# Feed-forward stage: final tile's layer-norm scale and shift moved to the vector engine, and the weight-splitting schedule on that engine rearranged

A Trainium2 kernel in raw Bass, reviewed for correctness before it was run.

## The reference

~~~python
import numpy as np
import jax
import jax.numpy as jnp
def _softmax(x, axis=-1):
    return jax.nn.softmax(x, axis=axis)
def _gelu(x):
    return jax.nn.gelu(x, approximate=True)
def _silu(x):
    return jax.nn.silu(x)
def _sigmoid(x):
    return jax.nn.sigmoid(x)
def _layernorm(x, axis=-1, eps=1e-5):
    m = jnp.mean(x, axis=axis, keepdims=True)
    v = jnp.var(x, axis=axis, keepdims=True)
    return (x - m) / jnp.sqrt(v + eps)
def _scatter_add(tgt, idx, src, axis=0):
    return tgt.at[idx].add(src)
def _segment_sum(src, seg, n):
    return jax.ops.segment_sum(src, seg, n)
kernel_name = 'mk_conv_seq_d1_conv_nhwc512_91566b'
def setup_inputs(seed: int = 0):
    np.random.seed(seed)
    _w = jnp.asarray
    def _rec_inputs():
        import jax
        import jax.numpy as jnp
        _gk = jax.random.key(seed)
        x = -0.0005847 + 1 * jax.random.normal(jax.random.fold_in(_gk, 1), (8, 30, 30, 512), jnp.float32)
        return x
    x = _rec_inputs()
    def _L0_conv_setup():
        import jax, jax.numpy as jnp
        import numpy as np
        B, GH, GW, D = (8, 30, 30, 512)
        NH, FF = (8, 2048)
        DK = D // NH
        LN_EPS = 1e-05
        def _spatial_indices(H, W):
            hs = np.arange(H * W) // W
            ws = np.arange(H * W) % W
            dh = hs[None, :] - hs[:, None]
            dw = ws[None, :] - ws[:, None]
            dist = np.sqrt(dh.astype(np.float64) ** 2 + dw.astype(np.float64) ** 2)
            dist_idx = np.minimum(dist.astype(np.int64), 59)
            angle = np.arctan2(dh.astype(np.float64), dw.astype(np.float64)) + np.pi
            dir_idx = (angle / (2.0 * np.pi) * 16.0).astype(np.int64) % 16
            dir_idx = np.where((dh == 0) & (dw == 0), 0, dir_idx)
            return (jnp.asarray(dist_idx), jnp.asarray(dir_idx))
        def _layer_norm(x, g, b):
            m = jnp.mean(x, axis=-1, keepdims=True)
            v = jnp.mean(jnp.square(x - m), axis=-1, keepdims=True)
            return (x - m) * jax.lax.rsqrt(v + LN_EPS) * g + b
        key = jax.random.key(seed)
        ks = jax.random.split(key, 16)
        s = 0.02
        return {'x': jax.random.normal(ks[0], (B, GH, GW, D), dtype=jnp.float32), 'w_q': jax.random.normal(ks[1], (D, D), dtype=jnp.float32) * s, 'b_q': jnp.zeros((D,), jnp.float32), 'w_k': jax.random.normal(ks[2], (D, D), dtype=jnp.float32) * s, 'b_k': jnp.zeros((D,), jnp.float32), 'w_v': jax.random.normal(ks[3], (D, D), dtype=jnp.float32) * s, 'b_v': jnp.zeros((D,), jnp.float32), 'w_o': jax.random.normal(ks[4], (D, D), dtype=jnp.float32) * s, 'b_o': jnp.zeros((D,), jnp.float32), 'dist_bias': jax.random.normal(ks[5], (60, NH), dtype=jnp.float32) * s, 'dir_bias': jax.random.normal(ks[6], (16, NH), dtype=jnp.float32) * s, 'ln1_g': jnp.ones((D,), jnp.float32), 'ln1_b': jnp.zeros((D,), jnp.float32), 'w1': jax.random.normal(ks[7], (D, FF), dtype=jnp.float32) * s, 'b1': jnp.zeros((FF,), jnp.float32), 'w2': jax.random.normal(ks[8], (FF, D), dtype=jnp.float32) * s, 'b2': jnp.zeros((D,), jnp.float32), 'ln2_g': jnp.ones((D,), jnp.float32), 'ln2_b': jnp.zeros((D,), jnp.float32)}
    _L0_conv_all = _L0_conv_setup()
    _L0_conv_in = {k: v for k, v in _L0_conv_all.items() if k in ('w_q', 'b_q', 'w_k', 'b_k', 'w_v', 'b_v', 'w_o', 'b_o', 'dist_bias', 'dir_bias', 'ln1_g', 'ln1_b', 'w1', 'b1', 'w2', 'b2', 'ln2_g', 'ln2_b', )}
    del _L0_conv_all
    return {
        "x": x,
        "L0_conv_w_q": _L0_conv_in["w_q"],
        "L0_conv_b_q": _L0_conv_in["b_q"],
        "L0_conv_w_k": _L0_conv_in["w_k"],
        "L0_conv_b_k": _L0_conv_in["b_k"],
        "L0_conv_w_v": _L0_conv_in["w_v"],
        "L0_conv_b_v": _L0_conv_in["b_v"],
        "L0_conv_w_o": _L0_conv_in["w_o"],
        "L0_conv_b_o": _L0_conv_in["b_o"],
        "L0_conv_dist_bias": _L0_conv_in["dist_bias"],
        "L0_conv_dir_bias": _L0_conv_in["dir_bias"],
        "L0_conv_ln1_g": _L0_conv_in["ln1_g"],
        "L0_conv_ln1_b": _L0_conv_in["ln1_b"],
        "L0_conv_w1": _L0_conv_in["w1"],
        "L0_conv_b1": _L0_conv_in["b1"],
        "L0_conv_w2": _L0_conv_in["w2"],
        "L0_conv_b2": _L0_conv_in["b2"],
        "L0_conv_ln2_g": _L0_conv_in["ln2_g"],
        "L0_conv_ln2_b": _L0_conv_in["ln2_b"],
    }
def reference(x, L0_conv_w_q, L0_conv_b_q, L0_conv_w_k, L0_conv_b_k, L0_conv_w_v, L0_conv_b_v, L0_conv_w_o, L0_conv_b_o, L0_conv_dist_bias, L0_conv_dir_bias, L0_conv_ln1_g, L0_conv_ln1_b, L0_conv_w1, L0_conv_b1, L0_conv_w2, L0_conv_b2, L0_conv_ln2_g, L0_conv_ln2_b):
    import jax
    import jax.numpy as jnp
    def _L0_conv_ref(x, w_q, b_q, w_k, b_k, w_v, b_v, w_o, b_o, dist_bias, dir_bias, ln1_g, ln1_b, w1, b1, w2, b2, ln2_g, ln2_b):
        import jax, jax.numpy as jnp
        import numpy as np
        B, GH, GW, D = (8, 30, 30, 512)
        NH, FF = (8, 2048)
        DK = D // NH
        LN_EPS = 1e-05
        def _spatial_indices(H, W):
            hs = np.arange(H * W) // W
            ws = np.arange(H * W) % W
            dh = hs[None, :] - hs[:, None]
            dw = ws[None, :] - ws[:, None]
            dist = np.sqrt(dh.astype(np.float64) ** 2 + dw.astype(np.float64) ** 2)
            dist_idx = np.minimum(dist.astype(np.int64), 59)
            angle = np.arctan2(dh.astype(np.float64), dw.astype(np.float64)) + np.pi
            dir_idx = (angle / (2.0 * np.pi) * 16.0).astype(np.int64) % 16
            dir_idx = np.where((dh == 0) & (dw == 0), 0, dir_idx)
            return (jnp.asarray(dist_idx), jnp.asarray(dir_idx))
        def _layer_norm(x, g, b):
            m = jnp.mean(x, axis=-1, keepdims=True)
            v = jnp.mean(jnp.square(x - m), axis=-1, keepdims=True)
            return (x - m) * jax.lax.rsqrt(v + LN_EPS) * g + b
        Bsz, H, W, d = x.shape
        S = H * W
        x_seq = x.reshape(Bsz, S, d)
        def heads(y):
            return y.reshape(Bsz, S, NH, DK).transpose(0, 2, 1, 3)
        q = heads(x_seq @ w_q + b_q)
        k = heads(x_seq @ w_k + b_k)
        v = heads(x_seq @ w_v + b_v)
        dist_idx, dir_idx = _spatial_indices(H, W)
        bias = (dist_bias[dist_idx] + dir_bias[dir_idx]).transpose(2, 0, 1)
        scores = jnp.einsum('bhid,bhjd->bhij', q, k) / jnp.sqrt(jnp.float32(DK))
        attn = jax.nn.softmax(scores + bias[None], axis=-1)
        ctx = jnp.einsum('bhij,bhjd->bhid', attn, v)
        ctx = ctx.transpose(0, 2, 1, 3).reshape(Bsz, S, d)
        attn_out = _layer_norm(ctx @ w_o + b_o + x_seq, ln1_g, ln1_b)
        h = jax.nn.gelu(attn_out @ w1 + b1, approximate=False)
        ff = h @ w2 + b2
        out = _layer_norm(ff + attn_out, ln2_g, ln2_b)
        return out.reshape(Bsz, H, W, d)
    def _gn(v, G=32, eps=1e-5):
        B_, H_, W_, C_ = v.shape
        g = v.reshape(B_, H_, W_, G, C_ // G)
        m = jnp.mean(g, axis=(1, 2, 4), keepdims=True)
        s = jnp.var(g, axis=(1, 2, 4), keepdims=True)
        return ((g - m) / jnp.sqrt(s + eps)).reshape(v.shape)
    def _ln_c(v, eps=1e-6):
        m = jnp.mean(v, axis=-1, keepdims=True)
        s = jnp.var(v, axis=-1, keepdims=True)
        return (v - m) / jnp.sqrt(s + eps)
    def _ln_t(v, eps=1e-5):
        m = jnp.mean(v, axis=-1, keepdims=True)
        s = jnp.var(v, axis=-1, keepdims=True)
        return (v - m) / jnp.sqrt(s + eps)
    def _to_tokens(v):
        B_, H_, W_, C_ = v.shape
        return v.reshape(B_, H_ * W_, C_)
    def _from_tokens(t, like):
        return t.reshape(like.shape)
    x = _L0_conv_ref(x, L0_conv_w_q, L0_conv_b_q, L0_conv_w_k, L0_conv_b_k, L0_conv_w_v, L0_conv_b_v, L0_conv_w_o, L0_conv_b_o, L0_conv_dist_bias, L0_conv_dir_bias, L0_conv_ln1_g, L0_conv_ln1_b, L0_conv_w1, L0_conv_b1, L0_conv_w2, L0_conv_b2, L0_conv_ln2_g, L0_conv_ln2_b)
    return x
_drawn_inputs = setup_inputs
def setup_inputs(seed=0):
    import zlib
    import numpy as np
    out = dict(_drawn_inputs(seed))
    spreads = {'L0_conv_b_q': (0.0, 0.8),
     'L0_conv_b_k': (0.0, 2.0),
     'L0_conv_b_v': (0.0, 0.329),
     'L0_conv_b_o': (0.0, 0.1),
     'L0_conv_ln1_g': (1.0, 0.2),
     'L0_conv_ln1_b': (0.0, 0.1),
     'L0_conv_b1': (0.0, 0.1),
     'L0_conv_b2': (0.0, 0.1),
     'L0_conv_ln2_g': (1.0, 0.2),
     'L0_conv_ln2_b': (0.0, 0.1)}
    factors = {'L0_conv_w_q': 8.0,
     'L0_conv_w_k': 8.0,
     'L0_conv_w_v': 7.861,
     'L0_conv_dist_bias': 8.0,
     'L0_conv_dir_bias': 8.0}
    for name, (base, spread) in spreads.items():
        noise = np.random.default_rng([zlib.crc32(name.encode()), seed]).standard_normal(out[name].shape)
        drawn = base * np.exp(spread * noise) if base else spread * noise
        out[name] = jnp.asarray(drawn.astype(out[name].dtype))
    for name, factor in factors.items():
        out[name] = (out[name] * factor).astype(out[name].dtype)
    return out
~~~

## The kernel before

This version passed the check below.

Parts that the change does not touch are left out, as marked.

~~~python
from contextlib import ExitStack
import concourse.bass as bass
from concourse import mybir
F32 = mybir.dt.float32
F32R = mybir.dt.float32r
I32 = mybir.dt.int32
ALU = mybir.AluOpType
ACT = mybir.ActivationFunctionType
P = 128
IMAGES, GRID, D = 8, 30, 512
S = GRID * GRID
NH = 8
DK = D // NH
FF = 2048
KC = D // P
PAIRS = NH // 2
FC = FF // P
LN_EPS = 1e-5
DISTS, DIRS = 60, 16
ROWS = 4
TILE = ROWS * GRID
TILES = -(-GRID // ROWS)
LAST = S - (TILES - 1) * TILE
SPAD = TILES * TILE
HALF = S // 2
SHIFTS = GRID + ROWS * (TILES - 1) + 2
UROWS, UCOLS = SHIFTS + ROWS - 1, 2 * GRID - 1
WINDOW = SHIFTS * GRID
SCALE = DK ** -0.5
def tile_rows(t):
    return TILE if t < TILES - 1 else LAST
def prepare(nc, dram, x_hi, x_lo, wv, v, k_hi1, q_hi2, ident, spread):
    with ExitStack() as ctx:
        def sb(name, shape, dt=F32):
            return ctx.enter_context(nc.sbuf_tensor(name, shape, dt))
        def sem(name):
            return ctx.enter_context(nc.semaphore(name))
        CH = 413
        NCH = UROWS * UCOLS // CH
# ... lines 40 to 44 left out
        u_ps = ctx.enter_context(nc.psum_tensor("u_ps", [P, 4, 512], F32))
# ... lines 46 to 57 left out
        with nc.Block() as block:
# ... lines 59 to 96 left out
            def _(dve):
                for j in range(NCH):
                    dve.wait_ge(u_ready, j + 1)
                    nc.vector.tensor_copy(u_sb[:, j * CH:(j + 1) * CH], u_ps[0:NH, j % 4, 0:CH]).then_inc(u_copied, 1)
                n = 0
                for i in range(2):
# ... lines 103 to 113 left out
            @block.gpsimd
            def _(pool):
                nc.gpsimd.memset(ident[:, :], 0.0).then_inc(constant_step, 1)
                nc.gpsimd.memset(spread[:, :, :], -1.0).then_inc(constant_step, 1)
                pool.wait_ge(constant_step, 2)
                nc.gpsimd.affine_select(out=ident[:, :], in_=ident[:, :], compare_op=ALU.not_equal, fill=1.0,
                                        base=0, pattern=[[-1, TILE]], channel_multiplier=1).then_inc(constant_step, 1)
                flat = spread[:, :, :].rearrange("p a n -> p (a n)")
                nc.gpsimd.affine_select(out=flat, in_=flat, compare_op=ALU.is_ge, fill=0.0, base=0,
                                        pattern=[[1, SPAD]], channel_multiplier=-TILE).then_inc(constant_step, 1)
                pool.wait_ge(constant_step, 4)
                nc.gpsimd.affine_select(out=flat, in_=flat, compare_op=ALU.is_ge, fill=0.0, base=TILE - 1,
                                        pattern=[[-1, SPAD]], channel_multiplier=TILE)
                for t in range(TILES):
                    nc.gpsimd.memset(v[:, t, :, DK:DK + 1], 1.0)
                nc.gpsimd.memset(q_hi2[:, :, S:SPAD].bitcast(F32), 0.0).then_inc(constant_step, 1)
                pool.wait_ge(constant_step, 5)
                nc.gpsimd.memset(k_hi1[DK:DK + TILES, :, :].bitcast(F32), 1.0)
            @block.tensor
# ... lines 133 to 139 left out
def attention(nc, dram, images, x_hi, x_lo, wv, v, k_hi1, q_hi2, ident, spread):
    with ExitStack() as ctx:
        def sb(name, shape, dt=F32):
            return ctx.enter_context(nc.sbuf_tensor(name, shape, dt))
        def ps(name):
            return ctx.enter_context(nc.psum_tensor(name, [P, 2, 512], F32))
        def sem(name):
            return ctx.enter_context(nc.semaphore(name))
        STEPS = NH * TILES
        RING = 4
# ... lines 150 to 190 left out
        N = None
        FIRST = [[(N, N, N), (N, 0, N), (1, N, N), (2, N, 3), (4, N, N), (5, N, 6), (7, N, N), (N, N, N)],
                 [(N, N, N), (N, N, N), (N, 0, N), (1, N, N), (2, N, 3), (4, N, 5), (6, N, 7), (N, N, N)]]
        FIRST_V = [[], [], [0, 1], [2, 3], [4, 5], [6, 7], [], []]
        TURN_V = 6
        WEIGHED = [[0, 1, 1, 1, 1, 1, 1, 2], [1, 0, 1, 1, 1, 1, 1, 2]]
# ... lines 197 to 201 left out
        def projected(h):
            return h // 2 + 1 if h % 2 == 0 and h // 2 + 1 < PAIRS else None
        def each_image(eng, image):
            with eng.Fori(0, images - 1) as b:
                image(b, True)
# ... lines 207 to 214 left out
        with nc.Block() as block:
# ... lines 216 to 240 left out
            @block.gpsimd
            def _(pool):
                def lower_qk(b, h):
                    s, j, r = h % 2, h // 2 % 2, DK * (h % 2)
                    pool.wait_ge(hi_copied, b * NH + (h + 1))
                    nc.gpsimd.tensor_tensor(q_lom[0:DK, s, 0:S], q_f[r:r + DK, j], q_hi2[r:r + DK, s, 0:S].bitcast(F32),
                                            ALU.subtract).then_inc(q_lo_done, 1)
                    pool.wait_ge(q_lo_done, b * NH + (h + 1))
                    nc.gpsimd.tensor_tensor(k_hilo[DK:P, s], k_f[r:r + DK, j], k_hilo[r:r + DK, s].bitcast(F32),
                                            ALU.subtract).then_inc(lo_split, 1)
                    pool.wait_ge(lo_split, b * NH + (h + 2))
                def lower_x(b, k):
                    pool.wait_ge(x_upper_done, b * KC + (k + 1))
                    nc.gpsimd.tensor_tensor(x_lo[:, k], x_lo[:, k].bitcast(F32), x_hi[:, k].bitcast(F32),
                                            ALU.subtract).then_inc(x_split, 1)
                    pool.wait_ge(x_split, b * KC + (k + 2))
                def image(b, has_next):
                    lower_qk(b, 0)
# ... lines 259 to 329 left out
            def _(dve):
                def take_v(b, t):
                    dve.wait_ge(v_ready, b * TILES + (t + 2))
                    m = tile_rows(t)
                    nc.vector.tensor_tensor(v[0:m, t, :, 0:DK], st[(t // 2 + 1) % 2][0:m, t % 2, :].rearrange("p (h n) -> p h n", n=DK),
                                            bv[0:m, :].rearrange("p (h n) -> p h n", n=DK), ALU.add).then_inc(v_staged, 1)
                def first_max(b, h, t):
                    top = (SHIFTS - ROWS + 1 - ROWS * t) * GRID + GRID - 1
                    for n in range(2):
                        dve.wait_ge(first_ready, b * (2 * STEPS) + (2 * (TILES * h + t) + n + 1))
                        dve.sem_inc(first_seen, 1)
                        nc.vector.tensor_tensor_reduce(s1[0:TILE, n, 0:HALF], s1[0:TILE, n, 0:HALF], window(h, TILE, top)[:, n],
                                                       1.0, -3e38, ALU.add, ALU.max, half_maxima[:, n, t:t + 1]).then_inc(maxed, 1)
                def join_max(b, h):
                    dve.wait_ge(maxed, b * (2 * STEPS) + 2 * TILES * (h + 1))
                    nc.vector.tensor_tensor(maxima[:, :], half_maxima[:, 0], half_maxima[:, 1], ALU.max).then_inc(max_joined, 1)
                def spread_max(b, h):
                    dve.wait_ge(turned, b * NH + (h + 1))
                    a = s1[0:TILES, 0:1, 0:TILE].to_broadcast([TILES, TILES, TILE])
                    nc.vector.tensor_tensor(q_lom[DK:DK + TILES, h % 2, :].rearrange("p (a n) -> p a n", a=TILES),
                                            a, spread[:, :, :], ALU.mult).then_inc(max_spread, 1)
                def add_bias(b, h, t):
                    s, m = TILES * h + t, tile_rows(t)
# ... lines 353 to 356 left out
                    nc.vector.tensor_tensor(halves(probs[0:m, s % RING, :]), st[s % 2][0:m, :, 0:HALF], window(h, m, top),
                                            ALU.add).then_inc(biased, 1)
                dve.wait_ge(small_landed, 48)
                dve.wait_ge(bias_landed, 16 * ROWS)
                def image(b, has_next):
# ... lines 362 to 370 left out
                    for h in range(NH):
                        for t in range(TILES):
# ... lines 373 to 378 left out
                            for i in (after, between):
                                if i is not N:
                                    first_max(b, h + 1, i)
                            if t == TILES - 2 and h + 1 < NH:
                                join_max(b, h + 1)
                each_image(dve, image)
            @block.tensor
            def _(pe):
                def project(b, i, c):
# ... lines 388 to 398 left out
                    for k in range(KC):
                        for w, xs in ((0, x_hi), (0, x_lo), (1, x_hi)):
                            for n in range(2):
                                mm = nc.tensor.matmul(out[:, n, 0:HALF], w_qk[:, i, w, k, :],
                                                      xs[:, k, n * HALF:(n + 1) * HALF],
                                                      start=(k == 0 and w == 0 and xs is x_hi),
                                                      stop=(k == KC - 1 and w == 1))
                    mm.then_inc(qk_ready, 1)
                def project_v(b, t, between):
# ... lines 408 to 414 left out
                    for k in range(KC):
                        for xs, w in ((x_hi, 0), (x_hi, 1), (x_lo, 0)):
                            mm = nc.tensor.matmul(st[(t // 2 + 1) % 2][0:m, t % 2, :], xs[:, k, t * TILE:t * TILE + m], wv[:, w, k],
                                                  start=(k == 0 and xs is x_hi and w == 0),
                                                  stop=(k == KC - 1 and xs is x_lo))
                        if k == KC // 2 - 1 and between:
                            first_scores(b, 0, between[0])
                    mm.then_inc(v_ready, 1)
# ... lines 423 to 459 left out
                def weigh_values(b, h, t, h_next=None, between=None):
# ... lines 461 to 464 left out
                    for n in range(2):
                        mm = nc.tensor.matmul(ct[0:DK + 1, n, 0:HALF], v[0:m, t, h], probs[0:m, i % RING, n * HALF:(n + 1) * HALF],
                                              start=(t == 0), stop=(t == TILES - 1))
                        if n == 0 and between is not N:
                            first_scores(b, h_next, between)
                    mm.then_inc(pv_done, 1)
                def image(b, has_next):
# ... lines 472 to 477 left out
                    for h in range(NH):
                        for t in range(TILES):
                            before, after, between = FIRST[projected(h) is not None][t] if h + 1 < NH else (N, N, N)
                            if t == TILES - 1 and h + 1 < NH:
                                turn_max(b, h + 1)
                            if before is not N:
                                first_scores(b, h + 1, before)
                            scores(b, h, t)
                            late.append((h, t))
                            if t == 0 and projected(h):
                                project(b, 0, projected(h))
                            if after is not N:
                                first_scores(b, h + 1, after)
                            for u in range(WEIGHED[projected(h) is not None][t] if late[1:] else 0):
                                weigh_values(b, *late.pop(0), h + 1, between if not u else N)
                            if t == 1 and projected(h):
                                project(b, 1, projected(h))
                    if has_next:
# ... lines 496 to 500 left out
TOKENS = IMAGES * S
SUB = 120
SUBS = 3
TT = SUB * SUBS
NT = TOKENS // TT
NEWTON = 3
RSQRT_MAGIC = 0x5F3759DF
def feed_forward(nc, dram):
    with ExitStack() as ctx:
        def sb(name, shape, dt=F32):
            return ctx.enter_context(nc.sbuf_tensor(name, shape, dt))
        def ps(name, shape):
            return ctx.enter_context(nc.psum_tensor(name, shape, F32))
        def sem(name):
            return ctx.enter_context(nc.semaphore(name))
        wo = [sb(f"wo_{p}", [P, KC, D], F32R) for p in ("hi", "lo")]
        w1 = [sb(f"w1_{p}", [P, KC, FF], F32R) for p in ("hi", "lo")]
        w2 = [sb(f"w2_{p}", [P, FC, D], F32R) for p in ("hi", "lo")]
        bo_row, g1_row, be1_row, g2_row, be2_row = (sb(n, [SUB, D]) for n in ("bo_row", "g1_row", "be1_row", "g2_row", "be2_row"))
        b1_col = sb("b1_col", [P, FC])
        g1_col = sb("g1_col", [P, KC])
# ... lines 522 to 540 left out
        c_inv = sb("c_inv", [P, 2, TT])
        res = sb("res", [SUB, 2, SUBS, D])
        parts_t = [[sb(f"parts_{p}_{e}", [P, KC, TT], F32R) for p in ("hi", "lo")] for e in range(2)]
        g = sb("g", [P, 2, TT])
# ... lines 545 to 559 left out
        ln_step = sem("ln_step")
        ln_passed = sem("ln_passed")
        normed1 = sem("normed1")
        normed2 = sem("normed2")
        turned = sem("turned2")
        turn_staged = sem("turn_staged")
        a_hi = sem("a_hi")
        a_split = sem("a_split")
        h_ready = sem("h_ready")
        g_done = sem("g_done")
        h_hi = sem("h_hi")
        h_split = sem("h_split")
        y_step = sem("y_step")
        y_taken = sem("y_taken")
        scaled = sem("scaled")
        residual_ready = sem("residual_ready")
        out_ready = sem("out_ready")
        out_stored = [sem("out_stored_even"), sem("out_stored_odd")]
        LN_OPS = SUBS * 2 + 3 + 3 * NEWTON
        CONTEXT_AT, OUT_AT, NORM_AT, TURN_AT = 2, 6, 8, 13
        TURNED = [[]] * TURN_AT + [[0, 1, 2], [3]] + [[]] * (FC - TURN_AT - 2)
        TAKEN = [[]] * TURN_AT + [[0, 1], [2, 3]] + [[]] * (FC - TURN_AT - 2)
        def tiles(eng, front, body, tail):
            front(0, 0, 0)
            body(0, 0, 0, False, True)
            with eng.Fori(0, (NT - 2) // 2) as u:
                body(u * 2 + 1, u, 1, True, True)
                body(u * 2 + 2, u + 1, 0, True, True)
            body(NT - 1, (NT - 1) // 2, 1, True, False)
            tail(NT - 1, 1)
        def nothing(*_):
            return None
        with nc.Block() as block:
            @block.sync
            def _(sp):
                def load_context(t, c):
                    if c == 0:
                        sp.wait_ge(a_split, t * KC)
                    sp.wait_ge(ctx_split, t * KC + (c - 1 if c >= 2 else 0))
                    sp.sem_inc(sp_passed, 1)
                    sp.dma_start(c_raw[:, c % 2], dram["ctx"][c * P:(c + 1) * P, bass.ds(t * TT, TT)])\
                      .then_inc(ctx_landed[c % 2], 16)
                    for i in range(2):
                        sp.dma_start(c_inv[i * DK:(i + 1) * DK, c % 2],
                                     dram["inverse"][2 * c + i:2 * c + i + 1, bass.ds(t * TT, TT)].to_broadcast([DK, TT]))\
                          .then_inc(ctx_landed[c % 2], 16)
                def load_x(t, u, e):
                    sp.wait_ge(out_stored[e], u * 16)
                    sp.dma_start(res[:, e], dram["x"][bass.ds(t * TT, TT), :].rearrange("(s p) n -> p s n", p=SUB))\
                      .then_inc(x_landed[e], 16)
                def load_weights(n):
                    name, to, begin, end = weights[n]
                    with sp.Fori(begin, end) as k:
                        sp.dma_start(to[1][:, bass.ds(k, 1)].rearrange("p a n -> p (a n)").bitcast(F32),
                                     dram[name][bass.ds(k * P, P), :]).then_inc(weights_landed[n], 16)
                def front(t, u, e):
                    sp.dma_start(sums[:, :], dram["sums"].rearrange("h (a n) -> (h a) n", a=P // NH)).then_inc(sums_landed, 16)
                    load_weights(0)
                    for row, name in ((bo_row, "b_o"), (g1_row, "ln1_g"), (be1_row, "ln1_b"), (g2_row, "ln2_g"),
                                      (be2_row, "ln2_b"), (b2_row, "b2")):
                        sp.dma_start(row[:, :], dram[name].to_broadcast([SUB, D])).then_inc(rows_landed, 16)
                    for col, name in ((b1_col, "b1"), (g1_col, "ln1_g_col"), (be1_col, "ln1_b_col")):
# ... lines 622 to 633 left out
                    for n in range(3, len(weights)):
                        load_weights(n)
                def store(t, e):
                    sp.wait_ge(out_ready, t + 1)
                    sp.dma_start(dram["out"][bass.ds(t * TT, TT), :].rearrange("(s p) n -> p s n", p=SUB), res[:, e])\
                      .then_inc(out_stored[e], 16)
                def body(t, u, e, has_prev, has_next):
                    if has_next:
                        for c in range(KC):
                            load_context(t + 1, c)
                    if has_prev:
                        store(t - 1, 1 - e)
                    if has_next:
                        load_x(t + 1, u + e, 1 - e)
                tiles(sp, front, body, store)
                sp.wait_ge(out_stored[0], NT // 2 * 16)
                sp.wait_ge(out_stored[1], NT // 2 * 16)
            @block.gpsimd
            def _(pool):
                def divide_context(t, e):
                    for c in range(KC):
                        pool.wait_ge(ctx_landed[c % 2], (t * 2 + (c // 2 + 1)) * 48)
                        nc.gpsimd.tensor_tensor(c_raw[:, c % 2], c_raw[:, c % 2], c_inv[:, c % 2], ALU.mult).then_inc(divided, 1)
                        pool.wait_ge(ctx_hi, t * KC + (c + 1))
                        nc.gpsimd.tensor_tensor(parts_t[e][1][:, c], c_raw[:, c % 2], parts_t[e][0][:, c].bitcast(F32),
                                                ALU.subtract).then_inc(ctx_split, 1)
                def bias_x(u, e):
                    pool.wait_ge(x_landed[e], (u + 1) * 16)
                    for s in range(SUBS):
                        nc.gpsimd.tensor_tensor(res[:, e, s], res[:, e, s], bo_row[:, :], ALU.add).then_inc(x_biased, 1)
                def scale_and_shift(n, e, g_row, b_row, done):
                    for s in range(SUBS):
                        nc.gpsimd.tensor_tensor(res[:, e, s], res[:, e, s], g_row[:, :], ALU.mult).then_inc(scaled, 1)
                    pool.wait_ge(scaled, n * SUBS + SUBS)
                    for s in range(SUBS):
                        i = nc.gpsimd.tensor_tensor(res[:, e, s], res[:, e, s], b_row[:, :], ALU.add)
                    i.then_inc(done, 1)
                def body(t, u, e, has_prev, has_next):
                    if has_next:
                        divide_context(t + 1, 1 - e)
                    if has_prev:
                        pool.wait_ge(normed2, t * SUBS)
                        scale_and_shift(t * 2, 1 - e, g2_row, be2_row, out_ready)
                    if has_next:
                        bias_x(u + e, 1 - e)
                        pool.wait_ge(turned, t * KC + 2 * KC)
                        scale_and_shift(t * 2 + 1, 1 - e, g1_row, be1_row, residual_ready)
                def first(t, u, e):
                    nc.gpsimd.memset(ident[:, :], 0.0).then_inc(ident_set, 1)
                    pool.wait_ge(ident_set, 1)
                    nc.gpsimd.affine_select(out=ident[:, :], in_=ident[:, :], compare_op=ALU.not_equal, fill=1.0,
                                            base=0, pattern=[[-1, SUB]], channel_multiplier=1).then_inc(ident_set, 1)
                    pool.wait_ge(rows_landed, 16 * 9)
                    nc.gpsimd.tensor_tensor(be1_row[:, :], be1_row[:, :], b2_row[:, :], ALU.add).then_inc(rows_added, 1)
                    divide_context(t, e)
                    bias_x(u, e)
                    pool.wait_ge(rows_added, 1)
                    pool.wait_ge(turned, KC)
                    scale_and_shift(0, e, g1_row, be1_row, residual_ready)
                def tail(t, e):
                    pool.wait_ge(normed2, NT * SUBS)
                    scale_and_shift(2 * NT - 1, e, g2_row, be2_row, out_ready)
                tiles(pool, first, body, tail)
            @block.scalar
            def _(act):
                def weights_upper(n):
                    _, to, begin, end = weights[n]
                    act.wait_ge(weights_landed[n], (end - begin) * 16)
                    nc.scalar.activation(to[0][:, begin:end], to[1][:, begin:end].bitcast(F32), ACT.Copy).then_inc(weights_hi, 1)
                def context_upper(t, e, c):
                    act.wait_ge(divided, t * KC + (c + 1))
                    nc.scalar.activation(parts_t[e][0][:, c], c_raw[:, c % 2], ACT.Copy).then_inc(ctx_hi, 1)
                def take_turned(t, e, c):
                    act.wait_ge(turned, t * KC + (c + 1))
                    if c < 2:
                        act.wait_ge(ctx_split, t * KC + KC)
                    else:
                        act.wait_ge(a_split, t * KC + (c - 1))
                    nc.scalar.activation(c_raw[:, c % 2], z_ps[:, c % SUBS, 0:TT], ACT.Identity, bias=be1_col[:, c:c + 1],
                                         scale=g1_col[:, c:c + 1]).then_inc(turn_staged, 1)
                    act.wait_ge(turn_staged, t * KC + (c + 1))
                    nc.scalar.activation(parts_t[e][0][:, c], c_raw[:, c % 2], ACT.Copy).then_inc(a_hi, 1)
                def gelu(t, f):
                    act.wait_ge(h_ready, t * FC + (f + 1))
                    act.wait_ge(h_split, t * FC + (f - 1 if f >= 2 else 0))
                    nc.scalar.activation(g[:, f % 2], h_ps[:, f % 2, 0:TT], ACT.Gelu, bias=b1_col[:, f:f + 1])\
                      .then_inc(g_done, 1)
                    act.wait_ge(y_step, t * FC + (f - 1 if f >= 2 else 0))
                    act.wait_ge(g_done, t * FC + (f + 1))
                    nc.scalar.activation(h_t[0][:, f % 2], g[:, f % 2], ACT.Copy).then_inc(h_hi, 1)
                def front(t, u, e):
                    for n in range(2):
                        weights_upper(n)
# ... lines 727 to 734 left out
                    for c in range(KC):
                        take_turned(t, e, c)
                def body(t, u, e, has_prev, has_next):
                    for f in range(FC):
                        gelu(t, f)
                        if CONTEXT_AT <= f < CONTEXT_AT + KC and has_next:
                            context_upper(t + 1, 1 - e, f - CONTEXT_AT)
                        for c in TAKEN[f] if has_next else ():
                            take_turned(t + 1, 1 - e, c)
                tiles(act, front, body, nothing)
            @block.vector
            def _(dve):
                def then(i, q, n):
                    i.then_inc(ln_step, 1)
                    dve.wait_ge(ln_step, q * LN_OPS + n)
                def moments(q, e, s):
                    then(nc.vector.bn_stats(stats[:, :], res[:, e, s]), q, 2 * s + 1)
                    dve.sem_inc(ln_passed, 1)
                    then(nc.vector.bn_aggr(mean_var[:, s, :], stats[:, :]), q, 2 * s + 2)
                def inverse_roots(q):
                    n = 2 * SUBS
                    bits = root[:, :].bitcast(I32)
                    then(nc.vector.tensor_scalar(var[:, :], mean_var[:, :, 1], LN_EPS, None, ALU.add), q, n + 1)
                    then(nc.vector.tensor_scalar(bits, var[:, :].bitcast(I32), 1, None, ALU.logical_shift_right), q, n + 2)
                    then(nc.vector.tensor_scalar(bits, bits, -1.0, float(RSQRT_MAGIC), ALU.mult, ALU.add), q, n + 3)
                    n += 3
                    for _ in range(NEWTON):
                        then(nc.vector.tensor_tensor(step[:, :], root[:, :], root[:, :], ALU.mult), q, n + 1)
                        then(nc.vector.scalar_tensor_tensor(out=step[:, :], in0=step[:, :], scalar=-0.5, in1=var[:, :],
                                                            op0=ALU.mult, op1=ALU.mult), q, n + 2)
                        then(nc.vector.scalar_tensor_tensor(out=root[:, :], in0=step[:, :], scalar=1.5, in1=root[:, :],
                                                            op0=ALU.add, op1=ALU.mult), q, n + 3)
                        n += 3
                def normalise(e, done):
                    for s in range(SUBS):
                        nc.vector.tensor_scalar(res[:, e, s], res[:, e, s], mean_var[:, s, 0:1], root[:, s:s + 1],
                                                ALU.subtract, ALU.mult).then_inc(done, 1)
                def take_z(t, e, s):
                    dve.wait_ge(x_biased, t * SUBS + (s + 1))
                    dve.wait_ge(z_ready, t * SUBS + (s + 1))
                    nc.vector.tensor_tensor(res[:, e, s], z_ps[0:SUB, s, :], res[:, e, s], ALU.add).then_inc(z_taken, 1)
                    dve.wait_ge(z_taken, t * SUBS + (s + 1))
                def a_lower(t, e, c):
                    dve.wait_ge(a_hi, t * KC + (c + 1))
                    nc.vector.tensor_tensor(parts_t[e][1][:, c], c_raw[:, c % 2], parts_t[e][0][:, c].bitcast(F32),
                                            ALU.subtract).then_inc(a_split, 1)
                def h_lower(t, f):
                    dve.wait_ge(h_hi, t * FC + (f + 1))
                    nc.vector.tensor_tensor(h_t[1][:, f % 2], g[:, f % 2], h_t[0][:, f % 2].bitcast(F32),
                                            ALU.subtract).then_inc(h_split, 1)
                def take_y(t, e):
                    dve.wait_ge(residual_ready, t + 1)
                    dve.wait_ge(y_step, t * FC + FC)
                    for s in range(SUBS):
                        nc.vector.tensor_tensor(res[:, e, s], y_ps[0:SUB, s, :], res[:, e, s], ALU.add).then_inc(y_taken, 1)
                def weights_lower(n):
                    dve.wait_ge(weights_hi, n + 1)
                    _, to, begin, end = weights[n]
                    nc.vector.tensor_tensor(to[1][:, begin:end], to[1][:, begin:end].bitcast(F32),
                                            to[0][:, begin:end].bitcast(F32), ALU.subtract).then_inc(weights_lo, 1)
                def front(t, u, e):
                    dve.wait_ge(sums_landed, 16)
                    nc.vector.reciprocal(sums[:, :], sums[:, :]).then_inc(inverted, 1)
                    for n in range(3):
                        weights_lower(n)
                    for s in range(SUBS):
                        take_z(0, 0, s)
                        moments(0, 0, s)
                        if s < 2:
                            weights_lower(3 + s)
                    inverse_roots(0)
                    normalise(0, normed1)
                    for c in range(KC):
                        a_lower(0, 0, c)
                def body(t, u, e, has_prev, has_next):
                    for f in range(FC):
                        h_lower(t, f)
                        if not has_prev and f in (1, 3):
                            weights_lower(5 + f // 2)
                        if has_prev:
                            if f == 0:
                                dve.wait_ge(y_taken, t * SUBS)
                            if f < SUBS:
                                moments(t * 2, 1 - e, f)
                            if f == SUBS:
                                inverse_roots(t * 2)
                                normalise(1 - e, normed2)
                        if has_next:
                            if NORM_AT <= f < NORM_AT + SUBS:
                                take_z(t + 1, 1 - e, f - NORM_AT)
                                moments(t * 2 + 1, 1 - e, f - NORM_AT)
                            if f == NORM_AT + SUBS:
                                inverse_roots(t * 2 + 1)
                                normalise(1 - e, normed1)
                            for c in TAKEN[f]:
                                a_lower(t + 1, 1 - e, c)
                    take_y(t, e)
                def tail(t, e):
                    dve.wait_ge(y_taken, NT * SUBS)
                    for s in range(SUBS):
                        moments(NT * 2 - 1, e, s)
                    inverse_roots(NT * 2 - 1)
                    normalise(e, normed2)
                tiles(dve, front, body, tail)
            @block.tensor
            def _(pe):
                PASSES = ((0, 0), (0, 1), (1, 0))
                def project_out(t, e, s):
                    if s == 0:
                        pe.wait_ge(ctx_split, t * KC + KC)
                        pe.wait_ge(turn_staged, t * KC)
                    for k in range(KC):
                        for x, w in PASSES:
                            mm = nc.tensor.matmul(z_ps[0:SUB, s, :], parts_t[e][x][:, k, s * SUB:(s + 1) * SUB], wo[w][:, k, :],
                                                  start=(k + x + w == 0), stop=(k == KC - 1 and x == 1))
                    mm.then_inc(z_ready, 1)
                def turn(t, e, c):
                    if c == 0:
                        pe.wait_ge(normed1, t * SUBS + SUBS)
                    if c >= SUBS:
                        pe.wait_ge(turn_staged, t * KC + (c - SUBS + 1))
                    for s in range(SUBS):
                        mm = nc.tensor.transpose(z_ps[:, c % SUBS, s * SUB:(s + 1) * SUB], res[:, e, s, c * P:(c + 1) * P],
                                                 ident[:, :])
                    mm.then_inc(turned, 1)
                def widen(t, e, f):
                    if f == 0:
                        pe.wait_ge(a_split, t * KC + KC)
                    pe.wait_ge(g_done, t * FC + (f - 1 if f >= 2 else 0))
                    for k in range(KC):
                        for x, w in ((0, 0), (1, 0), (0, 1)):
                            mm = nc.tensor.matmul(h_ps[:, f % 2, 0:TT], w1[w][:, k, f * P:(f + 1) * P], parts_t[e][x][:, k, :],
                                                  start=(k + x + w == 0), stop=(k == KC - 1 and w == 1))
                    mm.then_inc(h_ready, 1)
                def narrow(t, f, first_tile):
                    pe.wait_ge(h_split, t * FC + (f + 1))
                    if first_tile and f % KC == 0:
                        pe.wait_ge(weights_lo, 4 + f // KC)
                    if f == 0:
                        pe.wait_ge(y_taken, t * SUBS)
                    for s in range(SUBS):
                        for x, w in PASSES:
                            mm = nc.tensor.matmul(y_ps[0:SUB, s, :], h_t[x][:, f % 2, s * SUB:(s + 1) * SUB], w2[w][:, f, :],
                                                  start=(f + x + w == 0), stop=(f == FC - 1 and x == 1))
                    mm.then_inc(y_step, 1)
                def front(t, u, e):
# ... lines 881 to 884 left out
                    for c in range(KC):
                        turn(0, 0, c)
                def body(t, u, e, has_prev, has_next):
                    for f in range(FC):
                        if not has_prev and f == 0:
                            pe.wait_ge(weights_lo, 3)
                        widen(t, e, f)
                        for c in TURNED[f] if has_next else ():
                            turn(t + 1, 1 - e, c)
                        if f:
                            narrow(t, f - 1, not has_prev)
                        if OUT_AT <= f < OUT_AT + SUBS and has_next:
                            project_out(t + 1, 1 - e, f - OUT_AT)
                    narrow(t, FC - 1, not has_prev)
                tiles(pe, front, body, nothing)
def build(nc, dram, images=IMAGES):
    with ExitStack() as ctx:
        def sb(name, shape, dt=F32):
            return ctx.enter_context(nc.sbuf_tensor(name, shape, dt))
# ... lines 904 to 928 left out
def kernel(**inputs):
# ... lines 930 to 947 left out
    dram = {name: nc.dram_tensor(name, a.shape, mybir.dt.from_np(a.dtype), kind="ExternalInput").ap()
            for name, a in arrays.items()}
    for name, shape in (("skew", (NH, GRID, UROWS * GRID)), ("qk_weights", (PAIRS, P, 4 * KC * P)),
                        ("ctx", (D, TOKENS)), ("sums", (NH, TOKENS)), ("inverse", (NH, TOKENS))):
        dram[name] = nc.dram_tensor(name, shape, F32, kind="Internal").ap()
    dram["out"] = nc.dram_tensor("out", (TOKENS, D), F32, kind="ExternalOutput").ap()
# ... lines 954 to 957 left out
~~~

## The change

The closing scale and shift of the last token tile sits on the critical path at the end of the kernel, so it moves from the GpSimd engine to the faster Vector engine, which has just normalised that tile. `scale_and_shift` becomes a shared helper that takes the engine as an argument, and the Pool program loses its tail. In the prologue, the low-part split of the `w2` quarters is pushed behind the first layer norm and into the first tile's loop, so that the first normalisation is reached sooner.

~~~diff
--- before.py
+++ after.py
@@ -586,8 +586,15 @@
                 body(u * 2 + 1, u, 1, True, True)
                 body(u * 2 + 2, u + 1, 0, True, True)
             body(NT - 1, (NT - 1) // 2, 1, True, False)
             tail(NT - 1, 1)
+        def scale_and_shift(eng, ops, n, e, g_row, b_row, done):
+            for s in range(SUBS):
+                ops.tensor_tensor(res[:, e, s], res[:, e, s], g_row[:, :], ALU.mult).then_inc(scaled, 1)
+            eng.wait_ge(scaled, n * SUBS + SUBS)
+            for s in range(SUBS):
+                i = ops.tensor_tensor(res[:, e, s], res[:, e, s], b_row[:, :], ALU.add)
+            i.then_inc(done, 1)
         def nothing(*_):
             return None
         with nc.Block() as block:
             @block.sync
@@ -660,25 +667,18 @@
                 def bias_x(u, e):
                     pool.wait_ge(x_landed[e], (u + 1) * 16)
                     for s in range(SUBS):
                         nc.gpsimd.tensor_tensor(res[:, e, s], res[:, e, s], bo_row[:, :], ALU.add).then_inc(x_biased, 1)
-                def scale_and_shift(n, e, g_row, b_row, done):
-                    for s in range(SUBS):
-                        nc.gpsimd.tensor_tensor(res[:, e, s], res[:, e, s], g_row[:, :], ALU.mult).then_inc(scaled, 1)
-                    pool.wait_ge(scaled, n * SUBS + SUBS)
-                    for s in range(SUBS):
-                        i = nc.gpsimd.tensor_tensor(res[:, e, s], res[:, e, s], b_row[:, :], ALU.add)
-                    i.then_inc(done, 1)
                 def body(t, u, e, has_prev, has_next):
                     if has_next:
                         divide_context(t + 1, 1 - e)
                     if has_prev:
                         pool.wait_ge(normed2, t * SUBS)
-                        scale_and_shift(t * 2, 1 - e, g2_row, be2_row, out_ready)
+                        scale_and_shift(pool, nc.gpsimd, t * 2, 1 - e, g2_row, be2_row, out_ready)
                     if has_next:
                         bias_x(u + e, 1 - e)
                         pool.wait_ge(turned, t * KC + 2 * KC)
-                        scale_and_shift(t * 2 + 1, 1 - e, g1_row, be1_row, residual_ready)
+                        scale_and_shift(pool, nc.gpsimd, t * 2 + 1, 1 - e, g1_row, be1_row, residual_ready)
                 def first(t, u, e):
                     nc.gpsimd.memset(ident[:, :], 0.0).then_inc(ident_set, 1)
                     pool.wait_ge(ident_set, 1)
                     nc.gpsimd.affine_select(out=ident[:, :], in_=ident[:, :], compare_op=ALU.not_equal, fill=1.0,
@@ -688,13 +688,10 @@
                     divide_context(t, e)
                     bias_x(u, e)
                     pool.wait_ge(rows_added, 1)
                     pool.wait_ge(turned, KC)
-                    scale_and_shift(0, e, g1_row, be1_row, residual_ready)
-                def tail(t, e):
-                    pool.wait_ge(normed2, NT * SUBS)
-                    scale_and_shift(2 * NT - 1, e, g2_row, be2_row, out_ready)
-                tiles(pool, first, body, tail)
+                    scale_and_shift(pool, nc.gpsimd, 0, e, g1_row, be1_row, residual_ready)
+                tiles(pool, first, body, nothing)
             @block.scalar
             def _(act):
                 def weights_upper(n):
                     _, to, begin, end = weights[n]
@@ -799,19 +796,19 @@
                         weights_lower(n)
                     for s in range(SUBS):
                         take_z(0, 0, s)
                         moments(0, 0, s)
-                        if s < 2:
-                            weights_lower(3 + s)
                     inverse_roots(0)
                     normalise(0, normed1)
+                    for n in range(3, 4):
+                        weights_lower(n)
                     for c in range(KC):
                         a_lower(0, 0, c)
                 def body(t, u, e, has_prev, has_next):
                     for f in range(FC):
                         h_lower(t, f)
-                        if not has_prev and f in (1, 3):
-                            weights_lower(5 + f // 2)
+                        if not has_prev and f in (1, 3, 5):
+                            weights_lower(4 + f // 2)
                         if has_prev:
                             if f == 0:
                                 dve.wait_ge(y_taken, t * SUBS)
                             if f < SUBS:
@@ -834,8 +831,11 @@
                     for s in range(SUBS):
                         moments(NT * 2 - 1, e, s)
                     inverse_roots(NT * 2 - 1)
                     normalise(e, normed2)
+                    dve.wait_ge(scaled, (NT * 2 - 1) * SUBS)
+                    dve.wait_ge(normed2, NT * SUBS)
+                    scale_and_shift(dve, nc.vector, NT * 2 - 1, e, g2_row, be2_row, out_ready)
                 tiles(dve, front, body, tail)
             @block.tensor
             def _(pe):
                 PASSES = ((0, 0), (0, 1), (1, 0))
~~~

## The check

The check is the build for the chip, then a run in the instruction-level simulator with its race detector on. The run must end, and the outputs must be finite and agree with the reference within bounds. The ways it can end:

A. it passes
B. a data race: two accesses to the same memory (SBUF, PSUM or DRAM) that nothing orders, a PSUM bank conflict among them
C. a semaphore race: a wait that different increments can meet, or an increment or clear that is not ordered with a wait and can change what the wait sees
D. deadlock or hang: instructions wait on each other for ever, whether the build finds the cycle, the simulator stops, or the run times out
E. NaN or inf turns up in an output or on the way
F. wrong values: finite, but they differ from the reference by more than the check allows
G. a read of memory that was never written or still holds another tile's data, or an access out of bounds
H. the build refuses the kernel: no space, an operand or instruction that the hardware rules do not allow, or a check of the builder such as low-precision accumulation
I. the chip stops the program with an error

## The review, before the run

Constants: `TOKENS` = 7200, `TT` = 360, so `NT` = 20 and `SUBS` = 3. The `Fori` covers t = 1..18; t = 0 and t = 19 are peeled.

**Weight split order.**
- There are seven groups. The front does 0, 1, 2 and then 3 through `range(3, 4)`. The first body does 4, 5, 6 at f = 1, 3, 5 through `4 + f // 2`. Each group is done once.
- PE waits `weights_lo` >= `4 + f // KC`, which is 4, 5, 6, 7 at narrow f = 0, 4, 8, 12. Group 3 is finished in the front.
- Group 4 follows `h_lower(0, 1)`, which needs only widen 1 and gelu 1. Narrow 4 is issued after widen 5, so no cycle forms. Groups 5 and 6 have more slack.
- `weights_lower(3)` now follows `normalise(0, normed1)`. It waits on `weights_hi` >= 4. The old Vector program met that wait before it produced `normed1`, so the ScalarE work behind it cannot depend on `normed1`. Safe.
- Data on `w2` is ordered ACT to DVE by `weights_hi` and DVE to PE by `weights_lo`. Safe.

**Tail data on `res[:, 1]`.**
- `normalise` raises `normed2` to 60 and DVE waits `NT * SUBS` = 60 before the in-place multiply. The three multiplies are followed by a wait on `scaled` >= 120, then the adds.
- `g2_row` and `be2_row` are DMA-loaded. Pool waited for `rows_landed` before its first `scaled` increment, and DVE waits on `scaled`, so the loads are ordered before DVE's reads.
- The final store waits `out_ready` >= 20, which needs all 19 Pool increments and the one from DVE. Values and shapes match the old code.

**`scaled`, now raised by two engines.**
- Pool performs calls n = 0..38, which is 117 increments. DVE waits for `(NT * 2 - 1) * SUBS` = 117 before adding 3 more.
- Pool's last wait is for 117, and no DVE increment can be among the first 117. The increments form one ordered chain.

**`out_ready`, also raised by two engines.** This is the place that deserves the least trust.
- Pool raises it once for each of tiles 0..18, reaching 19. DVE raises it once for tile 19. SP's `store` waits `out_ready` >= `t + 1`, so it waits for 19 before storing tile 18 from `res[:, 0]` and for 20 before storing tile 19.
- For SP's wait of 19 to mean that tile 18 is finished, DVE's increment must come after Pool's nineteenth.
- Pool's last call (n = 38) does three multiplies, waits `scaled` >= 117, does three adds, and only then fires `i.then_inc(done, 1)`.
- DVE's guard `dve.wait_ge(scaled, (NT * 2 - 1) * SUBS)` is met by the multiplies. It says nothing about the adds or about Pool's last `out_ready` increment.
- Other paths from that Pool increment to DVE:
  - `residual_ready` >= 20 was raised in Pool's body(18), before the n = 38 call.
  - `y_taken`, `h_hi` and `y_step` do not pass through that call.
  - Only SP observes Pool's nineteenth increment, and DVE never waits on SP's `out_stored`.
- The two increments are therefore unordered. With 18 from Pool and one from DVE, SP's wait for 19 passes while Pool may still be adding `be2_row` to `res[:, 0]`.
- In real timing Pool is ahead by most of body(19), so the simulated values should be right. A detector that reasons from ordering rather than observed times should still report that either increment can meet the wait. The old kernel raised `out_ready` from Pool alone, so the question did not arise. A `dve.wait_ge(out_ready, NT - 1)` before the helper would close it.

**Hang.** DVE's wait for 117 needs Pool's n = 38 multiplies. Those need `normed2` >= 57, which DVE raised at f = 3 of body(19). No cycle.

**Build and numerics.** The helper is in scope, `nothing` accepts any arguments, and the Vector operands are fp32 in SBUF starting at partition 0. The arithmetic is unchanged.

Chances: A 0.28, B 0.04, C 0.62, D 0.02, E 0.005, F 0.01, G 0.01, H 0.01, I 0.005.

Forecast: C

## The result

The version failed with a semaphore race.

~~~text
SemaphoreRace: DVE (I-7705) increments semaphore 181:out_ready from 19 to 20 and is not ordered after SP (I-5974)'s wait for it >= 19, which can be met by Pool (I-6213) (incremented it to 19) and also by this update: on hardware the wait may pass after either.
~~~

## The repair

A later version passed the same check. Against the failing version:

~~~diff
--- before.py
+++ after.py
@@ -568,18 +568,19 @@
         h_ready = sem("h_ready")
         g_done = sem("g_done")
         h_hi = sem("h_hi")
         h_split = sem("h_split")
         y_step = sem("y_step")
         y_taken = sem("y_taken")
         scaled = sem("scaled")
         residual_ready = sem("residual_ready")
         out_ready = sem("out_ready")
+        last_ready = sem("last_ready")
         out_stored = [sem("out_stored_even"), sem("out_stored_odd")]
         LN_OPS = SUBS * 2 + 3 + 3 * NEWTON
         CONTEXT_AT, OUT_AT, NORM_AT, TURN_AT = 2, 6, 8, 13
         TURNED = [[]] * TURN_AT + [[0, 1, 2], [3]] + [[]] * (FC - TURN_AT - 2)
         TAKEN = [[]] * TURN_AT + [[0, 1], [2, 3]] + [[]] * (FC - TURN_AT - 2)
         def tiles(eng, front, body, tail):
             front(0, 0, 0)
             body(0, 0, 0, False, True)
             with eng.Fori(0, (NT - 2) // 2) as u:
@@ -634,31 +635,33 @@
                     load_weights(1)
                     sp.wait_ge(inverse_stored, 16)
                     load_context(t, 0)
                     load_context(t, 1)
                     load_weights(2)
                     load_context(t, 2)
                     load_context(t, 3)
                     for n in range(3, len(weights)):
                         load_weights(n)
-                def store(t, e):
-                    sp.wait_ge(out_ready, t + 1)
+                def store(t, e, ready, n):
+                    sp.wait_ge(ready, n)
                     sp.dma_start(dram["out"][bass.ds(t * TT, TT), :].rearrange("(s p) n -> p s n", p=SUB), res[:, e])\
                       .then_inc(out_stored[e], 16)
                 def body(t, u, e, has_prev, has_next):
                     if has_next:
                         for c in range(KC):
                             load_context(t + 1, c)
                     if has_prev:
-                        store(t - 1, 1 - e)
+                        store(t - 1, 1 - e, out_ready, t)
                     if has_next:
                         load_x(t + 1, u + e, 1 - e)
-                tiles(sp, front, body, store)
+                def tail(t, e):
+                    store(t, e, last_ready, 1)
+                tiles(sp, front, body, tail)
                 sp.wait_ge(out_stored[0], NT // 2 * 16)
                 sp.wait_ge(out_stored[1], NT // 2 * 16)
             @block.gpsimd
             def _(pool):
                 def divide_context(t, e):
                     for c in range(KC):
                         pool.wait_ge(ctx_landed[c % 2], (t * 2 + (c // 2 + 1)) * 48)
                         nc.gpsimd.tensor_tensor(c_raw[:, c % 2], c_raw[:, c % 2], c_inv[:, c % 2], ALU.mult).then_inc(divided, 1)
                         pool.wait_ge(ctx_hi, t * KC + (c + 1))
@@ -828,19 +831,19 @@
                     take_y(t, e)
                 def tail(t, e):
                     dve.wait_ge(y_taken, NT * SUBS)
                     for s in range(SUBS):
                         moments(NT * 2 - 1, e, s)
                     inverse_roots(NT * 2 - 1)
                     normalise(e, normed2)
                     dve.wait_ge(scaled, (NT * 2 - 1) * SUBS)
                     dve.wait_ge(normed2, NT * SUBS)
-                    scale_and_shift(dve, nc.vector, NT * 2 - 1, e, g2_row, be2_row, out_ready)
+                    scale_and_shift(dve, nc.vector, NT * 2 - 1, e, g2_row, be2_row, last_ready)
                 tiles(dve, front, body, tail)
             @block.tensor
             def _(pe):
                 PASSES = ((0, 0), (0, 1), (1, 0))
                 def project_out(t, e, s):
                     if s == 0:
                         pe.wait_ge(ctx_split, t * KC + KC)
                         pe.wait_ge(turn_staged, t * KC)
                     for k in range(KC):
~~~

## Which parts matter

Each of these was run through the same check:

- only the part of the repair at lines 577 to 577 (from `out_stored = [sem("out_stored_even"), sem("out_stored_odd")]`) of the failing version: failed with a semaphore race, as before
- the repair without its part at lines 837 to 837 (from `scale_and_shift(dve, nc.vector, NT * 2 - 1, e, g2_row, be2_row, out_re`) of the failing version: failed with a semaphore race, as before

## Why

**The fault.** Before the change, Pool alone raised `out_ready`, once for each tile. The change removes Pool's tail and adds this to DVE's tail:

`scale_and_shift(dve, nc.vector, NT * 2 - 1, e, g2_row, be2_row, out_ready)`

`out_ready` now has two raisers. With `NT` = 20, Pool raises it for tiles 0 to 18 and DVE raises it for tile 19.

**The reader.** SP's `store` waits `sp.wait_ge(out_ready, t + 1)`. It therefore waits for 19 before storing tile 18 and for 20 before storing tile 19. The wait for 19 is meant to say that Pool has finished tile 18, but it only counts increments.

**What holds DVE back.** Before the helper DVE has `dve.wait_ge(scaled, (NT * 2 - 1) * SUBS)`, which is 117.

- Pool makes 39 calls of three multiplies each, so 117 is reached at the multiplies of its last call.
- Pool's three adds and `i.then_inc(done, 1)` come after that point.
- `dve.wait_ge(normed2, NT * SUBS)` concerns DVE's own work.
- No printed DVE wait is on SP's wait for 19 or on Pool's nineteenth increment.

So 18 increments from Pool and one from DVE could also make 19. In the run Pool did bring the count to 19, and DVE then moved it "from 19 to 20". The tool objects because nothing enforces that order: "on hardware the wait may pass after either".

**What the repair does.** It adds `last_ready`, which only DVE raises. `store` now takes its semaphore and count as arguments.

- The body calls `store(t - 1, 1 - e, out_ready, t)`, which waits for the same counts as before, 1 to 19.
- SP's new tail calls `store(t, e, last_ready, 1)`.
- All 19 `out_ready` increments now come from Pool, so 19 can only mean that Pool finished tile 18. This cures the fault and does not merely silence the check.

**Which lines matter.**

- The decisive line is DVE's call with `last_ready` in place of `out_ready`. Without it the rest of the repair fails as before.
- The declaration alone also fails as before. It is needed only so that the name exists.
- The SP lines are the other half. By reading, the declaration and DVE's call without the SP lines would leave SP waiting for an `out_ready` of 20 that never comes. That variant was not run.
- The reordered `weights_lower` calls have nothing to do with the message, and the repair leaves them alone.

**`scaled` for comparison.** It is still raised by both engines in the version that passed. There DVE first waits for 117, the full Pool count, so its increments cannot be among those that meet Pool's last wait.

By the same pattern, `dve.wait_ge(out_ready, NT - 1)` before the helper should also be sound. It was not run, and whether the check would accept it is not settled.

The runs also do not settle whether the early order ever occurs, or what values the failing version would have produced.

## On a chip

It could do harm, though the code makes that unlikely: if DVE's increment came before Pool's nineteenth, SP could start storing tile 18 while Pool was still adding `be2_row` to `res[:, 0]`, and wrong output could result with no hang. Pool normally has most of the last body as a lead, but if it ran late only its three adds would race DVE's three multiplies and three adds, and the Trainium skill's GPSIMD Engine Reference measures a two-input GpSimd add at about twice the Vector engine's time. This rests on the code and that page; no chip run is shown.

## The review in hindsight

The forecast was right in both letter and place. The deciding step was asking what the guard on `scaled` proves: it is "met by the multiplies. It says nothing about the adds or about Pool's last `out_ready` increment." The review then went through the other routes from Pool's nineteenth increment to DVE and found none. Counting 18 plus one against SP's wait for 19 gave the same two candidates that the tool names.

It also separated `scaled` from `out_ready` correctly, although both gained a second raiser. The passing version keeps `scaled` shared, which agrees with that judgement.

One claim goes further than any run: that `dve.wait_ge(out_ready, NT - 1)` "would close it". The message asks for order after SP's wait, while this guard gives order after Pool's increment. The shared `scaled` suggests that is enough, but it was not run. The repair used a separate semaphore instead.

## What to carry to other kernels

When work moves from one engine to another and keeps its completion semaphore, list every engine that raises that semaphore and every count waited for. For a wait on less than the total of all increments, check that the later engine's increments are ordered behind all the earlier engine's increments that the wait needs. A guard on an intermediate semaphore, such as one raised by the multiplies, does not order what the other engine does afterwards. Giving the new producer its own semaphore, with the matching wait moved to it, is a repair that passed here.
